# A change to a kernel

A Trainium2 kernel in Tile for eight cores. Each change is traced through the code before it is run; then its result is given, and at the end why.

## The inputs

From the reference program:

~~~python
kernel_name = 'mk_adj_preln_d2_adj_256_897faa'
~~~

The reference program's inputs, by name, type and shape, before any split over the cores:

~~~text
x: bfloat16 [64, 256, 256]
adj: bfloat16 [256, 256]
L0_gnn_W1: bfloat16 [256, 512]
L0_gnn_W2: bfloat16 [512, 1024]
L0_gnn_W3: bfloat16 [1024, 256]
L1_gnn_W1: bfloat16 [256, 128]
L1_gnn_b1: bfloat16 [128]
L1_gnn_W2: bfloat16 [128, 256]
L1_gnn_b2: bfloat16 [256]
~~~

## The kernel

This version passes the check below. Parts that the changes do not touch are left out, as marked.

~~~python
import numpy as np
from concourse.kernels.custom_comms.operand import get_peer_info
from concourse.libnrt import PhysicalAddress, physical_to_logical_core_id
from concourse import mybir, bass
f32 = mybir.dt.float32
bf = mybir.dt.bfloat16
AL = mybir.AluOpType
AF = mybir.ActivationFunctionType
AX = mybir.AxisListType
ET = mybir.EngineType
RG = [list(range(8))]
FA_, FB_, H = 32, 16, 128
LAM0 = -16.2
HL = 32.4 / (128 * FA_)
NB, ND, FD = 32, 16, 12
EPS = 1e-5
def input_shard_spec():
    return {"x": (("core_a", "core_b", "hbm"), None, None)}
def tables():
    I = np.eye(128, dtype=np.float32)
    SW = np.roll(I, 64, axis=1)
    PM = np.zeros((128, 128), np.float32)
    PS = np.zeros((128, 128), np.float32)
    SH = np.zeros((128, 128), np.float32)
    for m in range(128):
        e = m % 32
        base = 0 if m < 64 else 64
        PM[base + 2 * e, m] = PM[base + 2 * e + 1, m] = 1
        e = (m % 64) // 2
        PS[2 * e, m] = PS[2 * e + 1, m] = 1
        SH[64 + m % 64, m] = 1
    p = np.arange(128)
    lane = np.zeros((128, 8), np.float32)
    lane[:, 0] = np.where(p < 64, 1, -1)
    lane[:, 1] = (p % 2) * FB_
    lane[:, 2] = p * FA_
    fidx = np.tile(np.arange(64, dtype=np.float32) + 0.5, (128, 1))
    b0 = np.random.default_rng(0).standard_normal((1, 128)).repeat(128, 0).astype(np.float32)
    perm = np.zeros((128, 2, 128), np.float32)
    for n in range(128):
        perm[32 * (n // 64) + n % 32, (n % 64) // 32, 127 - n] = 1
    t1 = np.concatenate([SW, PM, PS, SH, b0, lane, fidx, perm.reshape(128, 256)], 1)
    thr = np.zeros((8, 128, 33), np.float32)
    for r in range(8):
        thr[r, :, :32] = 32 * r + np.arange(32)
        thr[r, :, 32] = 32 * r + (p % 64) // 2
    return I, np.ascontiguousarray(t1), np.ascontiguousarray(thr.reshape(8 * 128, 33))
class Gen:
    def __init__(self, g):
        self.g = g
        self.done = False
    def step(self, n=1):
        for _ in range(n):
            if self.done:
                return
            try:
                next(self.g)
            except StopIteration:
                self.done = True
    def drain(self):
        while not self.done:
            self.step()
def ln_units(tc, p, src, dst, b, nm):
    nc = tc.nc
    A, G = nc.scalar, nc.gpsimd
    st = p.tile([128, 2, 4], f32, name=f"st{nm}{b}", tag="lnst", bufs=3)
    for t in range(2):
        jk = p.tile([128, 256], bf, name=f"jk{nm}{b}{t}", tag="lnjk", bufs=2)
        A.activation(jk[:], src[:, b, t, :], AF.Copy, accum_out=st[:, t, 0:1])
        yield
    G.tensor_scalar(st[:, :, 1], st[:, :, 0], -1.0 / 256, None, AL.mult)
    yield
    for t in range(2):
        jk = p.tile([128, 256], bf, name=f"jq{nm}{b}{t}", tag="lnjk", bufs=2)
        A.activation(jk[:], src[:, b, t, :], AF.Square, bias=st[:, t, 1:2], accum_out=st[:, t, 2:3])
        yield
    G.tensor_scalar(st[:, :, 2], st[:, :, 2], 1.0 / 256, EPS, AL.mult, AL.add)
    yield
    A.activation(st[:, :, 3], st[:, :, 2], AF.Sqrt)
    rs = p.tile([128, 2, 2], f32, name=f"rs{nm}{b}", tag="lnrs", bufs=3)
    nc.vector.reciprocal(rs[:, :, 0], st[:, :, 3])
    G.tensor_tensor(rs[:, :, 1], rs[:, :, 0], st[:, :, 1], AL.mult)
    yield
    for t in range(2):
        A.activation(dst[:, b, t, :], src[:, b, t, :], AF.Relu, bias=rs[:, t, 1:2], scale=rs[:, t, 0:1])
        yield
def l0_gen(tc, p, bank, x, x1, wT, Ws, h, hn):
    nc = tc.nc
    P, A, V, G = nc.tensor, nc.scalar, nc.vector, nc.gpsimd
    W1, W2, W3 = Ws
    yield from ln_units(tc, p, x, h, 0, "a")
    yield from ln_units(tc, p, x, h, 1, "a")
    for bp in range(4):
        g2 = p.tile([128, 4, 2, 256], bf, name=f"g2_{bp}", tag="g2", bufs=2)
        for b2 in range(2):
            b = 2 * bp + b2
            g1 = p.tile([128, 2, 256], bf, name=f"g1_{b}", tag="g1", bufs=2)
            ps = bank()
            for ft in range(2):
                for t in range(2):
                    P.matmul(ps[:, 256 * ft:256 * ft + 256], h[:, b, t, 128 * ft:128 * ft + 128], wT[:, t, :], start=t == 0, stop=t == 1)
                yield
            A.activation(g1[:].rearrange("p a b -> p (a b)"), ps[:], AF.Copy)
            yield
            h1 = p.tile([128, 2, 512], bf, name=f"h1_{b}", tag="h1", bufs=2)
            for nt in range(2):
                ps = bank()
                for ft in range(2):
                    P.matmul(ps[:], g1[:, ft, 128 * nt:128 * nt + 128], W1[:, ft, :], start=ft == 0, stop=ft == 1)
                    yield
                A.activation(h1[:, nt, :], ps[:], AF.Relu)
            yield
            for hp in range(2):
                ps = bank()
                for k in range(2):
                    ht = 2 * hp + k
                    for t in range(2):
                        P.matmul(ps[:, 256 * k:256 * k + 256], h1[:, t, 128 * ht:128 * ht + 128], wT[:, t, :], start=t == 0, stop=t == 1)
                    yield
                A.activation(g2[:, 2 * hp:2 * hp + 2, b2, :], ps[:].rearrange("p (a b) -> p a b", a=2), AF.Copy)
        h2 = p.tile([128, 8, 512], bf, name=f"h2_{bp}", tag="h2", bufs=2)
        lnx = []
# ... lines 123 to 135 left out
        pm = p.tile([128, 2, 2, 256], bf, name=f"pm_{bp}", tag="pm", bufs=2)
# ... lines 137 to 145 left out
        for nt in range(2):
# ... lines 147 to 150 left out
            xo = p.tile([128, 2, 256], f32, name=f"xo{bp}{nt}", tag="xo", bufs=2)
# ... lines 152 to 156 left out
def lanczos(tc, p, q, Bm, WN, AV, RN, S, D2A, E2, nlam, QS, ident, psy, psd, psc, psf, Ib, psk, hook):
    nc = tc.nc
    V, A, G, P = nc.vector, nc.scalar, nc.gpsimd, nc.tensor
    NJ = 256
    F = nlam.shape[-1]
    Bms = [Bm, p.tile([128, 2, 256], f32, name="Bm2")]
    NE = p.tile([128, 256], f32, name="NEc")
# ... lines 164 to 167 left out
    Wr = p.tile([NB, 256], f32, name="Wr")
    Yr = [p.tile([NB, 128], f32, name=f"Yr{c}") for c in range(2)]
    Fs = [p.tile([128, 256], f32, name=f"Fs{c}") for c in range(2)]
    fold = None
    chain = {"r": None}
    def chain_prep(k):
        A.activation(QS[:, k % 32, :], nlam, AF.Identity, bias=D2A[:, k:k + 1])
        if k:
            G.tensor_scalar(NE[:, k:k + 1], E2[:, k - 1:k], -1.0, None, AL.mult)
    def chain_step(k):
        Q = QS[:, k % 32, :]
        if k:
            V.scalar_tensor_tensor(Q, chain["r"][:], NE[:, k:k + 1], Q, AL.mult, AL.add)
        if k < NJ - 1:
            r = q.tile([128, F], f32, name="rch")
            V.reciprocal(r[:], Q)
            chain["r"] = r
        KC = 512 // F
        if k % KC == KC - 1:
            mk = q.tile([128, 512], bf, name="mkc")
            k0 = (k + 1 - KC) % 32
            G.tensor_scalar(mk[:], QS[:, k0:k0 + KC, :].rearrange("p k f -> p (k f)"), 0.0, None, AL.is_lt)
            chain["mk"] = (mk, k)
    def chain_count():
        mk, k = chain.pop("mk")
        P.matmul(psk, Ib[:], mk[:], start=k == 512 // F - 1, stop=k == NJ - 1)
    for j in range(NJ):
        y = psy[0]
        cc = psc
# ... lines 197 to 204 left out
        N = Bms[cur]
# ... lines 206 to 211 left out
        Y = q.tile([128, 64], f32, name="Y")
# ... lines 213 to 215 left out
        h = q.tile([128, 2], f32, name="h")
        if nw > 0 and not last:
            for c in range(2):
                junk = q.tile([128, 96], f32, name="junk")
# ... lines 220 to 222 left out
        if not last:
            wn = q.tile([128, 2], f32, name="wn")
# ... lines 225 to 238 left out
        if fold is not None:
            st = (j - fold[1]) // 2 if (j - fold[1]) % 2 else -1
            a0, a1 = fold
            if st in (0, 1):
# ... lines 243 to 246 left out
                if st == 0:
                    for c in range(2):
                        A.activation(Wr[:].rearrange("a (g c i) -> a c g i", g=4, c=2)[:, c], tp[:, 128 * c:128 * c + 128].rearrange("a (g i) -> a g i", g=4), AF.Copy)
                else:
                    for c in range(2):
                        A.activation(Yr[c][:], tp[:, 128 * c:128 * c + 128], AF.Copy)
            elif st in (2, 3, 4, 5):
                c = (st - 2) // 2
                hs = slice(128 * (st % 2), 128 * (st % 2) + 128)
                P.matmul(psf[:, hs], Yr[c][:], Wr[:, hs], start=True, stop=True)
                A.activation(Fs[c][:, hs], psf[:, hs], AF.Copy)
                G.tensor_tensor(Bms[1 - cur][:, c, hs], Bms[cur][:, c, hs], Fs[c][:, hs], AL.add)
        if "mk" in chain and chain["mk"][1] < j - 2:
            chain_count()
        if not last:
            wx = AV[:, :, j + 1]
            hx = Yc if nw == 0 else h[:]
            if norm:
                wy = q.tile([128, 2], f32, name="wy")
                V.scalar_tensor_tensor(wy[:], wn[:], d2, hx, AL.mult, AL.add)
                V.tensor_scalar(wx, wy[:], S[:, j:j + 1], None, AL.mult)
            else:
                V.scalar_tensor_tensor(wx, wn[:], d2, hx, AL.mult, AL.add)
        if j >= 2:
            chain_step(j - 2)
        A.activation(D2A[:, j:j + 1], d2, AF.Copy, scale=rn)
        chain_prep(j)
        hook(j, "busy" if fold is not None and (j - fold[1]) % 2 else "end")
        if fold is not None and j - fold[1] == FD - 1:
            lo = fold[1]
            cur = 1 - cur
            fold = None
        if (j + 1) % NB == 0 and j + 1 <= NJ - NB:
            fold = (j + 1 - NB, j + 1)
    for k in (NJ - 2, NJ - 1):
        if "mk" in chain:
            chain_count()
        chain_step(k)
    chain_count()
def teig(tc, p, q, pp, K, d, e2, psk, fillh):
    nc = tc.nc
    V, A, G, P = nc.vector, nc.scalar, nc.gpsimd, nc.tensor
    V.tensor_scalar(e2[:, 0:255], e2[:, 0:255], 1e-24, None, AL.max)
    e = p.tile([128, 256], f32, name="e_")
    A.activation(e[:, 0:255], e2[:, 0:255], AF.Sqrt)
    NE = p.tile([128, H], f32, name="NE")
    ND_ = p.tile([128, H], f32, name="ND_")
    EE = p.tile([128, H + 1], f32, name="EE")
    V.memset(NE[:], 0.0)
    V.memset(EE[:], 0.0)
    V.tensor_scalar(NE[0:64, 1:H], e2[0:64, 0:H - 1], -1.0, None, AL.mult)
    V.tensor_scalar(NE[64:128, 1:H], e2[64:128, 254:127:-1], -1.0, None, AL.mult)
    V.tensor_copy(EE[0:64, 1:H], e[0:64, 0:H - 1])
    V.tensor_copy(EE[64:128, 1:H], e[64:128, 254:127:-1])
    V.tensor_scalar(ND_[0:64, :], d[0:64, 0:H], -1.0, None, AL.mult)
    V.tensor_scalar(ND_[64:128, :], d[64:128, 255:127:-1], -1.0, None, AL.mult)
    thr = K["thr"]
    def sturm(lam, F, nm):
        St = p.tile([128, H, F], f32, name="St" + nm)
        r = [p.tile([128, F], f32, name=f"r{k}" + nm) for k in range(2)]
        for k in range(0, H, 32):
            (V if k == 0 else G).tensor_tensor(St[:, k:k + 32, :], lam[:].unsqueeze(1).broadcast_to([128, 32, F]), ND_[:, k:k + 32].unsqueeze(2).broadcast_to([128, 32, F]), AL.add)
        ps = pp.tile([128, 512], f32, name="cnt", tag="bankA")
        KC = 512 // F
        mk = [q.tile([128, 512], bf, name="mk") for _ in range(H // KC)]
        for k in range(H):
            if k > 0:
                V.scalar_tensor_tensor(St[:, k, :], r[(k - 1) % 2][:], NE[:, k:k + 1], St[:, k, :], AL.mult, AL.add)
            if k < H - 1:
                V.reciprocal(r[k % 2][:], St[:, k, :])
            fillh()
            if k % KC == KC - 1:
                c = k // KC
                V.tensor_scalar(mk[c][:], St[:, c * KC:(c + 1) * KC, :].rearrange("p k f -> p (k f)"), 0.0, None, AL.is_gt)
                P.matmul(ps[:], K["Ib"][:], mk[c][:], start=c == 0, stop=c == H // KC - 1)
        cn = p.tile([128, F], f32, name="cn" + nm)
        V.tensor_reduce(cn[:], ps[:].rearrange("p (k f) -> p f k", f=F), AX.X, AL.add)
        lb = p.tile([128, 2, F], f32, name="lb" + nm)
        V.tensor_scalar(lb[:, 0, :], St[:, H - 1, :], 0.0, None, AL.is_gt)
        V.tensor_tensor(lb[:, 0, :], cn[:], lb[:, 0, :], AL.subtract)
        V.tensor_copy(lb[:, 1, :], St[:, H - 1, :])
        pb = pp.tile([128, 2 * F], f32, name="pb", tag="bankB")
        P.matmul(pb[:], K["SH"], lb[:].rearrange("p a f -> p (a f)"), start=True, stop=True)
        rl = p.tile([128, F], f32, name="rl" + nm)
        V.reciprocal(rl[:], St[:, H - 1, :])
        V.tensor_scalar(rl[:], rl[:], e2[:, 127:128], None, AL.mult)
        V.tensor_tensor(rl[:], pb[:, F:2 * F], rl[:], AL.subtract)
        V.tensor_scalar(rl[:], rl[:], 0.0, None, AL.is_gt)
        V.tensor_tensor(cn[:], cn[:], rl[:], AL.add)
        V.tensor_tensor(cn[:], cn[:], pb[:, 0:F], AL.add)
        return St, cn
    cn = p.tile([128, FA_], f32, name="cnA")
    V.tensor_reduce(cn[:], psk.rearrange("p (k f) -> p f k", f=FA_), AX.X, AL.add)
    cmp = p.tile([128, 32, FA_], bf, name="cmp")
    V.tensor_tensor(cmp[:], cn[:].unsqueeze(1).broadcast_to([128, 32, FA_]), thr.unsqueeze(2).broadcast_to([128, 32, FA_]), AL.is_le)
    red = p.tile([128, 32], f32, name="red")
    V.tensor_reduce(red[:], cmp[:], AX.X, AL.add)
    pm = pp.tile([128, 1], f32, name="pm", tag="bankB")
    rep = p.tile([128, 128], f32, name="rep")
    V.tensor_copy(rep[:].rearrange("p (a e b) -> p a e b", a=2, e=32), red[:].unsqueeze(1).unsqueeze(3).broadcast_to([128, 2, 32, 2]))
    P.matmul(pm[:], rep[:], K["ones"][:], start=True, stop=True)
    sc = p.tile([128, 4], f32, name="sc")
    V.tensor_scalar(sc[:, 0:1], pm[:], HL, LAM0 - 0.5 * HL, AL.mult, AL.add)
    V.memset(sc[:, 1:2], HL / (2 * FB_))
    lamB = p.tile([128, FB_], f32, name="lamB")
    V.tensor_scalar(lamB[:], K["fidx"][:, 0:FB_], K["lane"][:, 1:2], sc[:, 1:2], AL.add, AL.mult)
    V.tensor_scalar(lamB[:], lamB[:], sc[:, 0:1], None, AL.add)
    StB, cnB = sturm(lamB, FB_, "B")
    thl = K["thl"]
    le = p.tile([128, FB_], f32, name="le")
    ne = p.tile([128, 1], f32, name="ne")
    V.memset(le[:], 0.0)
    V.tensor_scalar(le[0:64, :], cnB[0:64, :], thl[0:64, :], None, AL.is_le)
    V.tensor_reduce(ne[:], le[:], AX.X, AL.add)
    pn = pp.tile([128, 1], f32, name="pn", tag="bankB")
    P.matmul(pn[:], K["PS"], ne[:], start=True, stop=True)
    nx = p.tile([128, 1], f32, name="nx")
    V.tensor_scalar(nx[:], pn[:], -1.0, 0.0, AL.add, AL.max)
    V.tensor_scalar(nx[:], nx[:], 0.5, K["lane"][:, 1:2], AL.add, AL.subtract)
    sel = p.tile([128, FB_], f32, name="sel")
    V.tensor_scalar(sel[:], K["fidx"][:, 0:FB_], nx[:], None, AL.is_equal)
    sm = p.tile([128, H, FB_], f32, name="sm")
    V.tensor_tensor(sm[:], StB[:], sel[:].unsqueeze(1).broadcast_to([128, H, FB_]), AL.mult)
    ss = p.tile([128, H], f32, name="ss")
    V.tensor_reduce(ss[:], sm[:], AX.X, AL.add)
    px = pp.tile([128, H], f32, name="px", tag="bankB")
    P.matmul(px[:], K["PM"], ss[:], start=True, stop=True)
    r = p.tile([128, H], f32, name="rr")
    V.reciprocal(r[:], px[:])
    cf = p.tile([128, H + 1], f32, name="cf")
    V.memset(cf[:], 0.0)
    V.tensor_tensor(cf[:, 1:H], EE[:, 1:H], r[:, 0:H - 1], AL.mult)
    qv = p.tile([128, 2], f32, name="qv")
    V.tensor_scalar(qv[:, 0:1], px[:, H - 1:H], -1.0, None, AL.mult)
    pq = pp.tile([128, 1], f32, name="pq", tag="bankC")
    P.matmul(pq[:], K["SW"], qv[:, 0:1], start=True, stop=True)
    det = p.tile([128, 4], f32, name="det")
    V.tensor_scalar(det[:, 0:1], pq[:], qv[:, 0:1], e2[:, 127:128], AL.mult, AL.subtract)
    V.tensor_scalar(det[:, 0:1], det[:, 0:1], 1e-12, None, AL.add)
    V.reciprocal(det[:, 1:2], det[:, 0:1])
    SC = 1e-3
    V.tensor_scalar(det[:, 2:3], pq[:], det[:, 1:2], SC, AL.mult, AL.mult)
    V.tensor_scalar(det[:, 3:4], e[:, 127:128], det[:, 1:2], SC, AL.mult, AL.mult)
    rs = p.tile([128, H], f32, name="rs")
    V.tensor_scalar(rs[:], r[:], -SC, None, AL.mult)
    b = K["b0"]
    for it in range(4):
        y = p.tile([128, H], f32, name=f"y{it}")
        V.tensor_tensor_scan(y[:], cf[:, 0:H], b, 0.0, AL.mult, AL.add)
        pY = pp.tile([128, 1], f32, name="pY", tag="bankC")
        P.matmul(pY[:], K["SW"], y[:, H - 1:H], start=True, stop=True)
        wv = p.tile([128, H], f32, name=f"wv{it}")
        V.tensor_tensor(wv[:], rs[:], y[:], AL.mult)
        zz = p.tile([128, H], f32, name=f"zz{it}")
        u = p.tile([128, 1], f32, name=f"u{it}")
        V.tensor_scalar(u[:], pY[:], det[:, 3:4], None, AL.mult)
        V.scalar_tensor_tensor(zz[:, H - 1:H], y[:, H - 1:H], det[:, 2:3], u[:], AL.mult, AL.subtract)
        V.tensor_tensor_scan(zz[:, H - 2::-1], cf[:, H - 1:0:-1], wv[:, H - 2::-1], zz[:, H - 1:H], AL.mult, AL.add)
        b = zz[:]
    return b
def lu_gen(tc, p, ps, WN, RN, ident, perm, sgn):
    nc = tc.nc
    V, A, G, P = nc.vector, nc.scalar, nc.gpsimd, nc.tensor
    M = p.tile([128, 160], f32, name="Mlu")
    sq = p.tile([128, 32], f32, name="sqlu")
    Vr = p.tile([128, 32], f32, name="Vrlu")
    GT = p.tile([128, 128], f32, name="GTlu")
    G.tensor_copy(M[:, 0:128], ident)
    for k in range(128):
        i = k % 32
        if i == 0:
            for c in range(2):
                P.matmul(ps[:, 0:32], perm[:, c, :], WN[:, c, k:k + 32], start=c == 0, stop=c == 1)
            if k:
                P.transpose(ps[:, 32:160], M[:, 0:128], ident)
            A.activation(sq[:], RN[:, k:k + 32], AF.Sqrt)
            A.activation(Vr[:], ps[:, 0:32], AF.Copy, scale=-1.0)
            if k:
                A.activation(GT[:], ps[:, 32:160], AF.Copy)
            yield
            dst = Vr[:] if k else M[:, 128:160]
            G.tensor_tensor(dst, Vr[:], sq[:], AL.mult)
            yield
            yield
            if k:
                P.matmul(ps[:, 0:32], GT[:], Vr[:], start=True, stop=True)
                A.activation(M[:, 128:160], ps[:, 0:32], AF.Copy)
                yield
                yield
                yield
        lo = 127 - k
        n = 160 - lo
        R = ps[:, 0:n]
        pv = 128 + i - lo
        P.matmul(R, ident[:, 127 - k:128 - k].broadcast_to([128, 128]), M[:, lo:160], start=True, stop=True)
        if k == 127:
            A.activation(sgn[:], R[:, pv:pv + 1], AF.Sign)
            break
        sg = p.tile([128, 4], f32, name=f"sg{k}", tag="sg", bufs=3)
        Rs = p.tile([128, 160], f32, name=f"Rs{k}", tag="Rs", bufs=3)
        A.activation(sg[:, 0:1], R[:, pv:pv + 1], AF.Sign)
        A.activation(Rs[:, 0:n], R, AF.Copy, scale=-1.0)
        A.activation(sg[:, 1:2], R[:, pv:pv + 1], AF.Identity, scale=sg[:, 0:1], bias=1.0)
        yield
        V.reciprocal(sg[:, 2:3], sg[:, 1:2])
        G.tensor_scalar(sg[:, 3:4], M[:, 128 + i:129 + i], sg[:, 2:3], sg[:, 0:1], AL.mult, AL.mult)
        yield
        V.scalar_tensor_tensor(M[:, lo:160], Rs[:, 0:n], sg[:, 3:4], M[:, lo:160], AL.mult, AL.add)
        yield
def kernel(tc, ins, outs):
    nc = tc.nc
    V, A, G, P = nc.vector, nc.scalar, nc.gpsimd, nc.tensor
# ... lines 459 to 464 left out
    with tc.sbuf_pool(name="g", bufs=1) as p, tc.psum_pool(name="ps", bufs=1) as pp:
        A0 = p.tile([128, 2, 256], bf, name="A0")
        Ap = p.tile([128, 2, 256], bf, name="Ap")
# ... lines 468 to 470 left out
            nc.scalar.dma_start(out=Ap[32 * g:32 * g + 32], in_=adj[64 * g:64 * g + 64, :].rearrange("(c i) m -> i c m", c=2))
        tI = p.tile([128, 128], f32, name="tI")
        nc.gpsimd.dma_start(out=tI[:], in_=tid[:, :])
        tab = p.tile([128, 7 * 128 + 8 + 64], f32, name="tab")
        K = {"I": tI[:]}
        for i, k in enumerate(("SW", "PM", "PS", "SH", "b0")):
            K[k] = tab[:, 128 * i:128 * i + 128]
        K["lane"] = tab[:, 640:648]
        K["fidx"] = tab[:, 648:712]
        perm = tab[:, 712:968].rearrange("p (c m) -> p c m", c=2)
        thrT = p.tile([128, 33], f32, name="thrT")
        nc.sync.dma_start(out=thrT[:], in_=thrd[bass.ds(pid * 128, 128), :])
        K["thr"] = thrT[:, 0:32]
        K["thl"] = thrT[:, 32:33]
        ones = p.tile([128, 1], f32, name="ones")
        V.memset(ones[:], 1.0)
        K["ones"] = ones
        Ib = p.tile([128, 128], bf, name="Ib")
        V.tensor_copy(Ib[:], K["I"])
        K["Ib"] = Ib
        x = p.tile([128, 8, 2, 256], bf, name="x")
        nc.sync.dma_start(out=x[:], in_=ins["x"][:, :, :].rearrange("b (p t) f -> p b t f", t=2))
        nc.gpsimd.dma_start(out=tab[:], in_=t1d[:, :])
        W1 = p.tile([128, 2, 512], bf, name="W1")
        W2 = p.tile([128, 4, 1024], bf, name="W2")
        W3 = p.tile([128, 8, 256], bf, name="W3")
# ... lines 497 to 499 left out
        V1 = p.tile([128, 2, 128], bf, name="V1")
        V2 = p.tile([128, 256], bf, name="V2")
        b1c = p.tile([128, 1], bf, name="b1c")
        b2r = p.tile([128, 256], bf, name="b2r")
        nc.sync.dma_start(out=V1[:], in_=ins["L1_gnn_W1"][:, :].rearrange("(a p) n -> p a n", p=128))
        nc.sync.dma_start(out=V2[:], in_=ins["L1_gnn_W2"][:, :])
        nc.sync.dma_start(out=b1c[:], in_=ins["L1_gnn_b1"][:].unsqueeze(1))
        nc.sync.dma_start(out=b2r[:], in_=ins["L1_gnn_b2"][:].unsqueeze(0).broadcast_to([128, 256]))
        b1f = p.tile([128, 1], f32, name="b1f")
        V.tensor_copy(b1f[:], b1c[:])
        x1 = p.tile([128, 8, 2, 256], f32, name="x1")
        h = p.tile([128, 8, 2, 256], bf, name="h")
        hn = h
        W = p.tile([128, 2, 256], f32, name="W")
        AV = p.tile([128, 2, 256], f32, name="AV")
        RN = p.tile([128, 256], f32, name="RN")
        S = p.tile([128, 256], f32, name="S")
        E2 = p.tile([128, 256], f32, name="E2")
        warm = p.tile([128, 2], f32, name="warm")
        V.memset(warm[:], 1.0)
        A.activation(warm[:, 1:2], warm[:, 0:1], AF.Sqrt)
        D2A = p.tile([128, 256], f32, name="D2A")
        Bm = p.tile([128, 2, 256], f32, name="Bm")
        sgn = p.tile([128, 1], f32, name="sgn")
        wT = p.tile([128, 2, 256], bf, name="wT")
        u_own = p.tile([128, 2, 32], bf, name="u_own")
        uall = p.tile([128, 8, 64], bf, name="uall")
        with tc.sbuf_pool(name="s0", bufs=1) as s0:
            banks = [0]
            def bank():
                banks[0] += 1
                return pp.tile([128, 512], f32, name=f"bk{banks[0]}", tag=f"l0_{banks[0] % 2}")
            psy = [pp.tile([128, 64], f32, name=f"psy{k}", tag=f"psy{k}") for k in range(1)]
            psd = pp.tile([128, 16], f32, name="psd", tag="psd")
            psk = pp.tile([128, 512], f32, name="psk", tag="psk")
            psc = pp.tile([128, 512], f32, name="psc", tag="psc")
            psf = pp.tile([128, 512], f32, name="psf", tag="psf")
            psl = pp.tile([128, 256], f32, name="psl", tag="psl")
            for t in range(2):
                tp = bank()
                tpb = pp.tile([128, 256], bf, name=f"tpb{t}", tag=f"l0_{t}")
                for t2 in range(2):
                    P.transpose(tpb[:, 128 * t2:128 * t2 + 128], A0[:, t2, :].rearrange("p (m u) -> p u m", u=2)[:, t, :], Ib[:])
                A.activation(wT[:, t, :], tpb[:], AF.Square)
            An = s0.tile([128, 2, 256], f32, name="An")
            for t in range(2):
                V.tensor_copy(An[:, t, :].rearrange("p (c g i) -> p g c i", g=4, c=2), A0[:, t, :].rearrange("p (g c i) -> p g c i", g=4, c=2))
            As = s0.tile([128, 2, 256], f32, name="As")
            dg = s0.tile([128, 10], f32, name="dg")
            jk = s0.tile([128, 2, 128], f32, name="jk")
            I4 = K["I"].rearrange("p (g i) -> p g i", g=4)
            Af = s0.tile([128, 2, 256], f32, name="Af")
            A.activation(Af[:], Ap[:], AF.Copy)
            for c in range(2):
                V.tensor_tensor(jk[:, c, :].rearrange("p (g i) -> p g i", g=4), Af[:, c, :].rearrange("p (g c i) -> p c g i", g=4, c=2)[:, c], I4, AL.mult)
            V.tensor_reduce(dg[:, 2:4], jk[:], AX.X, AL.add)
            for c in range(2):
                ta = bank()
                for t in range(2):
                    P.transpose(ta[:, 128 * t:128 * t + 128], An[:, t, 128 * c:128 * c + 128], K["I"])
                V.tensor_tensor(As[:, c, :].rearrange("p (m t) -> p t m", t=2), Af[:, c, :].rearrange("p (m t) -> p t m", t=2), ta[:, 0:256].rearrange("p (t m) -> p t m", t=2), AL.add)
            V.tensor_reduce(dg[:, 0:2], As[:], AX.X, AL.add)
            V.tensor_tensor(dg[:, 0:2], dg[:, 0:2], dg[:, 2:4], AL.subtract)
            V.tensor_scalar(dg[:, 8:10], dg[:, 0:2], 1e-30, None, AL.max)
            V.tensor_scalar(dg[:, 4:6], dg[:, 0:2], 0.0, None, AL.is_gt)
            A.activation(dg[:, 6:8], dg[:, 8:10], AF.Sqrt)
            V.reciprocal(dg[:, 2:4], dg[:, 6:8])
            V.tensor_tensor(dg[:, 2:4], dg[:, 2:4], dg[:, 4:6], AL.mult)
            dr = bank()
            for c in range(2):
                P.matmul(dr[:, 0:256].rearrange("p (g c i) -> p c g i", g=4, c=2)[:, c], dg[:, 2 + c:3 + c].broadcast_to([128, 128]), I4, start=True, stop=True)
            V.tensor_scalar(dg[:, 6:8], dg[:, 2:4], 8.0, None, AL.mult)
            for c in range(2):
                V.scalar_tensor_tensor(Bm[:, c, :], As[:, c, :], dg[:, 6 + c:7 + c], dr[:, 0:256], AL.mult, AL.mult)
            g0 = Gen(l0_gen(tc, s0, bank, x, x1, wT, (W1, W2, W3), h, hn))
            lu = Gen(lu_gen(tc, s0, psl, W, RN, K["I"], perm, sgn))
            with tc.sbuf_pool(name="r", bufs=3) as q, tc.manual_schedule(engines={ET.PE, ET.DVE, ET.Activation}):
                nlam = s0.tile([128, FA_], f32, name="nlam")
                G.tensor_scalar(nlam[:], K["fidx"][:, 0:FA_], K["lane"][:, 2:3], -HL, AL.add, AL.mult)
                G.tensor_scalar(nlam[:], nlam[:], -LAM0, None, AL.add)
                QS = s0.tile([128, 32, FA_], f32, name="QS")
                def hook(j, w):
                    odd = j % 2 == 1
                    if w == "dve":
                        if j >= 34 and odd:
                            lu.step(1)
                    else:
                        if j >= 34:
                            lu.step(1)
                        if w == "end" and j >= 4 and (j < 34 or odd):
                            g0.step(1)
                lanczos(tc, s0, q, Bm, W, AV, RN, S, D2A, E2, nlam[:], QS, K["I"], psy, psd, psc, psf, Ib, psk[:], hook)
            WT = p.tile([128, 2, 256], f32, name="WT")
            Wrev = s0.tile([128, 2, 128], f32, name="Wrev")
            G.tensor_copy(Wrev[:], W[:, :, 255:127:-1])
            for hf in range(2):
                wb = bank()
                for c in range(2):
                    P.transpose(wb[:, 128 * c:128 * c + 128], (W[:, c, 0:128] if hf == 0 else Wrev[:, c, :]), K["I"])
                    A.activation(WT[:, hf, :].rearrange("k (g c i) -> k c g i", g=4, c=2)[:, c], wb[:, 128 * c:128 * c + 128].rearrange("k (g i) -> k g i", g=4), AF.Copy, scale=-1.0)
            with tc.sbuf_pool(name="s1", bufs=1) as s1, tc.sbuf_pool(name="q1", bufs=3) as q1:
                class PT:
                    def tile(self, sh, dt, name, tag):
                        return pp.tile(sh, dt, name=name, tag={"bankA": "psy0", "bankB": "psc", "bankC": "psd"}[tag])
                ppt = PT()
                def fillh():
                    g0.step(2)
                    lu.step(1)
                z = teig(tc, s1, q1, ppt, K, D2A, E2, psk[:], fillh)
                lu.drain()
                g0.drain()
                zj = s1.tile([128, 128], f32, name="zj")
                nn = s1.tile([128, 8], f32, name="nn")
                V.tensor_tensor_reduce(zj[:], z, z, scale=1.0, scalar=0.0, op0=AL.mult, op1=AL.add, accum_out=nn[:, 0:1])
                V.tensor_copy(nn[:, 1:2], z[:, 127:128])
                pz = pp.tile([128, 2], f32, name="pz", tag="psd")
                P.matmul(pz[:], K["SW"], nn[:, 0:2], start=True, stop=True)
                V.tensor_tensor(nn[:, 2:3], nn[:, 0:1], pz[:, 0:1], AL.add)
                V.reciprocal(nn[:, 3:4], nn[:, 2:3])
                A.activation(nn[:, 2:3], nn[:, 3:4], AF.Sqrt)
                V.tensor_tensor(nn[:, 4:5], nn[:, 1:2], pz[:, 1:2], AL.subtract)
                V.tensor_scalar(nn[:, 4:5], nn[:, 4:5], K["lane"][:, 0:1], sgn[:], AL.mult, AL.mult)
                V.tensor_scalar(nn[:, 5:6], nn[:, 4:5], 0.0, 2.0, AL.is_gt, AL.mult)
                V.scalar_tensor_tensor(nn[:, 5:6], nn[:, 5:6], -1.0, nn[:, 2:3], AL.add, AL.mult)
                sq = s1.tile([128, 256], f32, name="sqr")
                A.activation(sq[:], RN[:], AF.Sqrt)
                zs = s1.tile([128, 128], f32, name="zs")
                V.scalar_tensor_tensor(zs[0:64, :], z[0:64, :], nn[0:64, 5:6], sq[0:64, 0:128], AL.mult, AL.mult)
                V.scalar_tensor_tensor(zs[64:128, :], z[64:128, :], nn[64:128, 5:6], sq[64:128, 255:127:-1], AL.mult, AL.mult)
                zp = pp.tile([128, 128], f32, name="zp", tag="psc")
                P.transpose(zp[:], zs[:], K["I"])
                Zt = s1.tile([128, 2, 32], f32, name="Zt")
                V.tensor_copy(Zt[:], zp[:].rearrange("k (a e) -> k a e", a=2)[:, :, 0:32])
                up = pp.tile([128, 2, 32], f32, name="up", tag="psf")
# ... lines 634 to 641 left out
        with tc.sbuf_pool(name="s2", bufs=1) as s2:
            tags = ["psy0", "psl", "psd", "psc", "psf", "psk", "l0_0", "l0_1"]
            cnt = [0]
            def bk():
                cnt[0] += 1
                return pp.tile([128, 512], f32, name=f"f{cnt[0]}", tag=tags[cnt[0] % 8])
            U = s2.tile([128, 2, 256], bf, name="U")
            V.tensor_copy(U[:].rearrange("p t (r e) -> p t r e", r=8), uall[:].rearrange("p r (t e) -> p t r e", t=2))
            UT = s2.tile([128, 2, 256], bf, name="UT")
            for et in range(2):
                tb = pp.tile([128, 256], bf, name=f"utb{et}", tag=f"l0_{et}")
# ... lines 653 to 655 left out
            ob = s2.tile([128, 8, 2, 256], bf, name="ob")
            every = s2.tile([128, 4, 8, 1024], bf, name="every")
            for bp in range(4):
                ag = s2.tile([128, 2, 2, 256], bf, name=f"ag{bp}", tag="ag", bufs=2)
# ... lines 660 to 669 left out
                hh = s2.tile([128, 512], bf, name=f"hh{bp}", tag="hh", bufs=2)
                A.activation(hh[:], ps[:], AF.Relu, bias=b1f[:])
                o = s2.tile([128, 2, 2, 256], bf, name=f"o{bp}", tag="o", bufs=2)
# ... lines 673 to 700 left out
~~~

## The check

Each version is built for the chip and then run in the instruction-level simulator with its race detector on. The run must end, and the outputs must be finite and agree with the reference within bounds. A version can fail by a data race, a semaphore race, a deadlock, NaN or inf, wrong values, a read of memory that it has not written, or a refusal by the build. The simulator fills memory that was never written with NaN and refuses most reads of bytes that still belong to an earlier tile. Tile gives a tile its slot at its first write; tiles of one tag take their slots in the order in which the code first writes them, while other ready work may be reordered; a deadlock over slots is found when the kernel is built. The race detector takes semaphore waits and drains, with what follows from them, as order. Queue order serves between TensorE's matmuls and transposes, except in the row-tile case below; on another engine it does not order a compute instruction's write after an earlier compute instruction's read, whatever the distance. It also counts as data races, when nothing orders them, two engines on one PSUM bank and 32-partition quadrant, reads included; two matmuls from different row tiles of one tiling mode into one bank and quadrant; and two Pool instructions in which different Q7 cores both read or both write the same 16 partitions, the cores being counted from each operand's start partition. A wait on an engine's compute instruction covers its earlier compute instructions. Most reads of SBUF or PSUM bytes last written under another tensor's name are refused, padding included.

## Change 1, to the kernel above

~~~diff
--- before.py
+++ after.py
@@ -9,7 +9,7 @@
 AX = mybir.AxisListType
 ET = mybir.EngineType
 RG = [list(range(8))]
-FA_, FB_, H = 32, 16, 128
+FA_, FB_, H = 32, 8, 128
 LAM0 = -16.2
 HL = 32.4 / (128 * FA_)
 NB, ND, FD = 32, 16, 12
@@ -39,7 +39,8 @@
     perm = np.zeros((128, 2, 128), np.float32)
     for n in range(128):
         perm[32 * (n // 64) + n % 32, (n % 64) // 32, 127 - n] = 1
-    t1 = np.concatenate([SW, PM, PS, SH, b0, lane, fidx, perm.reshape(128, 256)], 1)
+    DF = I - np.eye(128, k=1, dtype=np.float32)
+    t1 = np.concatenate([SW, PM, PS, SH, b0, lane, fidx, perm.reshape(128, 256), DF], 1)
     thr = np.zeros((8, 128, 33), np.float32)
     for r in range(8):
         thr[r, :, :32] = 32 * r + np.arange(32)
@@ -78,6 +79,7 @@
     yield
     A.activation(st[:, :, 3], st[:, :, 2], AF.Sqrt)
     rs = p.tile([128, 2, 2], f32, name=f"rs{nm}{b}", tag="lnrs", bufs=3)
+    yield
     nc.vector.reciprocal(rs[:, :, 0], st[:, :, 3])
     G.tensor_tensor(rs[:, :, 1], rs[:, :, 0], st[:, :, 1], AL.mult)
     yield
@@ -286,72 +288,111 @@
 def teig(tc, p, q, pp, K, d, e2, psk, fillh):
     nc = tc.nc
     V, A, G, P = nc.vector, nc.scalar, nc.gpsimd, nc.tensor
-    V.tensor_scalar(e2[:, 0:255], e2[:, 0:255], 1e-24, None, AL.max)
-    e = p.tile([128, 256], f32, name="e_")
-    A.activation(e[:, 0:255], e2[:, 0:255], AF.Sqrt)
+    F = FB_
+    thr = K["thr"]
+    cn = p.tile([128, FA_], f32, name="cnA")
+    V.tensor_reduce(cn[:], psk.rearrange("p (k f) -> p f k", f=FA_), AX.X, AL.add)
+    G.tensor_scalar(e2[:, 0:255], e2[:, 0:255], 1e-24, None, AL.max)
     NE = p.tile([128, H], f32, name="NE")
     ND_ = p.tile([128, H], f32, name="ND_")
     EE = p.tile([128, H + 1], f32, name="EE")
-    V.memset(NE[:], 0.0)
-    V.memset(EE[:], 0.0)
-    V.tensor_scalar(NE[0:64, 1:H], e2[0:64, 0:H - 1], -1.0, None, AL.mult)
-    V.tensor_scalar(NE[64:128, 1:H], e2[64:128, 254:127:-1], -1.0, None, AL.mult)
-    V.tensor_copy(EE[0:64, 1:H], e[0:64, 0:H - 1])
-    V.tensor_copy(EE[64:128, 1:H], e[64:128, 254:127:-1])
-    V.tensor_scalar(ND_[0:64, :], d[0:64, 0:H], -1.0, None, AL.mult)
-    V.tensor_scalar(ND_[64:128, :], d[64:128, 255:127:-1], -1.0, None, AL.mult)
-    thr = K["thr"]
-    def sturm(lam, F, nm):
-        St = p.tile([128, H, F], f32, name="St" + nm)
-        r = [p.tile([128, F], f32, name=f"r{k}" + nm) for k in range(2)]
-        for k in range(0, H, 32):
-            (V if k == 0 else G).tensor_tensor(St[:, k:k + 32, :], lam[:].unsqueeze(1).broadcast_to([128, 32, F]), ND_[:, k:k + 32].unsqueeze(2).broadcast_to([128, 32, F]), AL.add)
-        ps = pp.tile([128, 512], f32, name="cnt", tag="bankA")
-        KC = 512 // F
-        mk = [q.tile([128, 512], bf, name="mk") for _ in range(H // KC)]
-        for k in range(H):
-            if k > 0:
-                V.scalar_tensor_tensor(St[:, k, :], r[(k - 1) % 2][:], NE[:, k:k + 1], St[:, k, :], AL.mult, AL.add)
-            if k < H - 1:
-                V.reciprocal(r[k % 2][:], St[:, k, :])
-            fillh()
-            if k % KC == KC - 1:
-                c = k // KC
-                V.tensor_scalar(mk[c][:], St[:, c * KC:(c + 1) * KC, :].rearrange("p k f -> p (k f)"), 0.0, None, AL.is_gt)
-                P.matmul(ps[:], K["Ib"][:], mk[c][:], start=c == 0, stop=c == H // KC - 1)
-        cn = p.tile([128, F], f32, name="cn" + nm)
-        V.tensor_reduce(cn[:], ps[:].rearrange("p (k f) -> p f k", f=F), AX.X, AL.add)
-        lb = p.tile([128, 2, F], f32, name="lb" + nm)
-        V.tensor_scalar(lb[:, 0, :], St[:, H - 1, :], 0.0, None, AL.is_gt)
-        V.tensor_tensor(lb[:, 0, :], cn[:], lb[:, 0, :], AL.subtract)
-        V.tensor_copy(lb[:, 1, :], St[:, H - 1, :])
-        pb = pp.tile([128, 2 * F], f32, name="pb", tag="bankB")
-        P.matmul(pb[:], K["SH"], lb[:].rearrange("p a f -> p (a f)"), start=True, stop=True)
-        rl = p.tile([128, F], f32, name="rl" + nm)
-        V.reciprocal(rl[:], St[:, H - 1, :])
-        V.tensor_scalar(rl[:], rl[:], e2[:, 127:128], None, AL.mult)
-        V.tensor_tensor(rl[:], pb[:, F:2 * F], rl[:], AL.subtract)
-        V.tensor_scalar(rl[:], rl[:], 0.0, None, AL.is_gt)
-        V.tensor_tensor(cn[:], cn[:], rl[:], AL.add)
-        V.tensor_tensor(cn[:], cn[:], pb[:, 0:F], AL.add)
-        return St, cn
-    cn = p.tile([128, FA_], f32, name="cnA")
-    V.tensor_reduce(cn[:], psk.rearrange("p (k f) -> p f k", f=FA_), AX.X, AL.add)
-    cmp = p.tile([128, 32, FA_], bf, name="cmp")
-    V.tensor_tensor(cmp[:], cn[:].unsqueeze(1).broadcast_to([128, 32, FA_]), thr.unsqueeze(2).broadcast_to([128, 32, FA_]), AL.is_le)
-    red = p.tile([128, 32], f32, name="red")
-    V.tensor_reduce(red[:], cmp[:], AX.X, AL.add)
-    pm = pp.tile([128, 1], f32, name="pm", tag="bankB")
-    rep = p.tile([128, 128], f32, name="rep")
-    V.tensor_copy(rep[:].rearrange("p (a e b) -> p a e b", a=2, e=32), red[:].unsqueeze(1).unsqueeze(3).broadcast_to([128, 2, 32, 2]))
-    P.matmul(pm[:], rep[:], K["ones"][:], start=True, stop=True)
+    e = p.tile([128, 256], f32, name="e_")
+    G.memset(NE[:], 0.0)
+    G.memset(EE[:], 0.0)
+    G.tensor_scalar(NE[0:64, 1:H], e2[0:64, 0:H - 1], -1.0, None, AL.mult)
+    G.tensor_scalar(NE[64:128, 1:H], e2[64:128, 254:127:-1], -1.0, None, AL.mult)
+    G.tensor_scalar(ND_[0:64, :], d[0:64, 0:H], -1.0, None, AL.mult)
+    G.tensor_scalar(ND_[64:128, :], d[64:128, 255:127:-1], -1.0, None, AL.mult)
+    NEp = NE[:].rearrange("p (k u) -> p u k", u=2)
+    NDp = ND_[:].rearrange("p (k u) -> p u k", u=2)
+    pf = pp.tile([128, FA_], f32, name="pf", tag="bankB")
+    P.matmul(pf[:], K["DF"], cn[:], start=True, stop=True)
+    M = p.tile([128, 128], f32, name="Mle")
+    V.tensor_scalar(M[:].rearrange("p (a e b) -> p a e b", a=2, e=32), thr.unsqueeze(1).unsqueeze(3).broadcast_to([128, 2, 32, 2]), cn[:, 0:1], None, AL.is_ge)
+    df = p.tile([128, FA_ + 1], f32, name="df")
+    G.memset(df[:, FA_:FA_ + 1], float(FA_))
+    V.tensor_copy(df[:, 0:FA_], pf[:])
+    C = p.tile([128, H // 2, 2, 2, F], f32, name="Cst")
+    A1 = p.tile([128, H // 2, F], f32, name="A1st")
+    A.activation(C[:, :, 0, 0, :], NEp[:, 0].unsqueeze(2).broadcast_to([128, H // 2, F]), AF.Copy)
+    A.activation(e[:, 0:255], e2[:, 0:255], AF.Sqrt)
+    pm = pp.tile([128, FA_ + 1], f32, name="pm", tag="bankC")
+    P.matmul(pm[:], M[:], df[:], start=True, stop=True)
     sc = p.tile([128, 4], f32, name="sc")
-    V.tensor_scalar(sc[:, 0:1], pm[:], HL, LAM0 - 0.5 * HL, AL.mult, AL.add)
-    V.memset(sc[:, 1:2], HL / (2 * FB_))
-    lamB = p.tile([128, FB_], f32, name="lamB")
-    V.tensor_scalar(lamB[:], K["fidx"][:, 0:FB_], K["lane"][:, 1:2], sc[:, 1:2], AL.add, AL.mult)
-    V.tensor_scalar(lamB[:], lamB[:], sc[:, 0:1], None, AL.add)
-    StB, cnB = sturm(lamB, FB_, "B")
+    jl = p.tile([128, FA_], f32, name="jl")
+    V.tensor_scalar(jl[:], pm[:, 0:FA_], K["thl"], None, AL.is_le)
+    V.tensor_reduce(sc[:, 1:2], jl[:], AX.X, AL.add)
+    V.tensor_scalar(sc[:, 0:1], pm[:, FA_:FA_ + 1], sc[:, 1:2], HL, AL.add, AL.mult)
+    V.tensor_scalar(sc[:, 0:1], sc[:, 0:1], LAM0 - (0.5 + FA_) * HL, None, AL.add)
+    lam = p.tile([128, F], f32, name="lamB")
+    V.tensor_scalar(lam[:], K["lamo"], sc[:, 0:1], None, AL.add)
+    St = p.tile([128, 8, 18, F], f32, name="St")
+    G.memset(St[:, 0, 0, :], 0.0)
+    G.memset(St[:, 0, 1, :], 1.0)
+    for a, b, E in ((0, 8, V), (8, 24, G), (24, 40, G), (40, 64, G)):
+        lb_ = lam[:].unsqueeze(1).broadcast_to([128, b - a, F])
+        E.tensor_tensor(C[:, a:b, 1, 0, :], lb_, NDp[:, 0, a:b].unsqueeze(2).broadcast_to([128, b - a, F]), AL.add)
+        E.tensor_tensor(A1[:, a:b, :], lb_, NDp[:, 1, a:b].unsqueeze(2).broadcast_to([128, b - a, F]), AL.add)
+        E.tensor_tensor(C[:, a:b, 0, 1, :], A1[:, a:b, :], C[:, a:b, 0, 0, :], AL.mult)
+        E.tensor_tensor(C[:, a:b, 1, 1, :], A1[:, a:b, :], C[:, a:b, 1, 0, :], AL.mult)
+        E.tensor_tensor(C[:, a:b, 1, 1, :], C[:, a:b, 1, 1, :], NEp[:, 1, a:b].unsqueeze(2).broadcast_to([128, b - a, F]), AL.add)
+    ps = pp.tile([128, 512], f32, name="cnt", tag="bankA")
+    G.tensor_copy(EE[0:64, 1:H], e[0:64, 0:H - 1])
+    G.tensor_copy(EE[64:128, 1:H], e[64:128, 254:127:-1])
+    def count(b):
+        sg = q.tile([128, 17, F], bf, name="sgs")
+        A.activation(sg[:], St[:, b, 1:18, :], AF.Sign)
+        pr = q.tile([128, 16, F], bf, name="prs")
+        G.tensor_tensor(pr[:], sg[:, 1:17, :], sg[:, 0:16, :], AL.mult)
+        return pr
+    prs = {}
+    for k in range(H // 2):
+        b, m = divmod(k, 8)
+        T = q.tile([128, 2, 2, F], f32, name="Tst")
+        if k == 0:
+            prev = St[:, 0, 0:2, :]
+        else:
+            b0_, m0 = divmod(k - 1, 8)
+            prev = St[:, b0_, 2 * m0 + 2:2 * m0 + 4, :]
+        V.tensor_tensor(T[:], C[:, k], prev.unsqueeze(2).broadcast_to([128, 2, 2, F]), AL.mult)
+        V.tensor_tensor(St[:, b, 2 * m + 2:2 * m + 4, :], T[:, 0], T[:, 1], AL.add)
+        if b < 7:
+            if m == 3:
+                mx = q.tile([128, F], f32, name="mxs")
+                G.tensor_tensor(mx[:], St[:, b, 8, :], St[:, b, 9, :], AL.abs_max)
+                G.tensor_scalar(mx[:], mx[:], 1e-30, 1e8, AL.max, AL.mult)
+            if m == 5:
+                rc = q.tile([128, F], f32, name="rcs")
+                V.reciprocal(rc[:], mx[:])
+                G.tensor_tensor(C[:, k + 3].rearrange("p i o f -> p (i o) f"), C[:, k + 3].rearrange("p i o f -> p (i o) f"), rc[:].unsqueeze(1).broadcast_to([128, 4, F]), AL.mult)
+            if m == 7:
+                G.tensor_tensor(St[:, b + 1, 0:2, :], St[:, b, 16:18, :], rc[:].unsqueeze(1).broadcast_to([128, 2, F]), AL.mult)
+        if b and m == 1:
+            prs[b - 1] = count(b - 1)
+        if b and m == 5:
+            P.matmul(ps[:, 0:16 * F], K["Ib"][:], prs.pop(b - 1)[:].rearrange("p k f -> p (k f)"), start=b == 1, stop=False)
+        fillh()
+    pr = count(7)
+    ql = p.tile([128, 2, F], f32, name="ql")
+    V.reciprocal(ql[:, 1, :], St[:, 7, 16, :])
+    V.tensor_tensor(ql[:, 1, :], ql[:, 1, :], St[:, 7, 17, :], AL.mult)
+    rl = p.tile([128, F], f32, name="rl")
+    V.reciprocal(rl[:], ql[:, 1, :])
+    V.tensor_scalar(rl[:], rl[:], e2[:, 127:128], None, AL.mult)
+    P.matmul(ps[:, 0:16 * F], K["Ib"][:], pr[:].rearrange("p k f -> p (k f)"), start=False, stop=True)
+    gq = p.tile([128, F], f32, name="gq")
+    V.tensor_scalar(gq[:], ql[:, 1, :], 0.0, None, AL.is_gt)
+    cn2 = p.tile([128, F], f32, name="cn2")
+    V.tensor_reduce(cn2[:], ps[:, 0:16 * F].rearrange("p (k f) -> p f k", f=F), AX.X, AL.add)
+    cnB = p.tile([128, F], f32, name="cnB")
+    V.tensor_scalar(cnB[:], cn2[:], 0.5, 64.0, AL.mult, AL.add)
+    V.tensor_tensor(ql[:, 0, :], cnB[:], gq[:], AL.subtract)
+    pb = pp.tile([128, 2 * F], f32, name="pb", tag="bankB")
+    P.matmul(pb[:], K["SH"], ql[:].rearrange("p a f -> p (a f)"), start=True, stop=True)
+    V.tensor_tensor(rl[:], pb[:, F:2 * F], rl[:], AL.subtract)
+    V.scalar_tensor_tensor(cnB[:], rl[:], 0.0, cnB[:], AL.is_gt, AL.add)
+    V.tensor_tensor(cnB[:], cnB[:], pb[:, 0:F], AL.add)
+    fillh()
     thl = K["thl"]
     le = p.tile([128, FB_], f32, name="le")
     ne = p.tile([128, 1], f32, name="ne")
@@ -365,19 +406,24 @@
     V.tensor_scalar(nx[:], nx[:], 0.5, K["lane"][:, 1:2], AL.add, AL.subtract)
     sel = p.tile([128, FB_], f32, name="sel")
     V.tensor_scalar(sel[:], K["fidx"][:, 0:FB_], nx[:], None, AL.is_equal)
-    sm = p.tile([128, H, FB_], f32, name="sm")
-    V.tensor_tensor(sm[:], StB[:], sel[:].unsqueeze(1).broadcast_to([128, H, FB_]), AL.mult)
-    ss = p.tile([128, H], f32, name="ss")
-    V.tensor_reduce(ss[:], sm[:], AX.X, AL.add)
-    px = pp.tile([128, H], f32, name="px", tag="bankB")
-    P.matmul(px[:], K["PM"], ss[:], start=True, stop=True)
+    sm = p.tile([128, 8, 18, F], f32, name="sm")
+    ss = p.tile([128, 8, 18], f32, name="ss")
+    V.tensor_tensor(sm[:].rearrange("p b s f -> p (b s) f"), St[:].rearrange("p b s f -> p (b s) f"), sel[:].unsqueeze(1).broadcast_to([128, 144, F]), AL.mult)
+    V.tensor_reduce(ss[:].rearrange("p b s -> p (b s)"), sm[:].rearrange("p b s f -> p (b s) f"), AX.X, AL.add)
+    px = pp.tile([128, 8, 18], f32, name="px", tag="bankB")
+    P.matmul(px[:].rearrange("p b s -> p (b s)"), K["PM"], ss[:].rearrange("p b s -> p (b s)"), start=True, stop=True)
+    fillh()
+    r0 = p.tile([128, 8, 16], f32, name="rr0")
+    V.reciprocal(r0[:], px[:, :, 2:18])
     r = p.tile([128, H], f32, name="rr")
-    V.reciprocal(r[:], px[:])
+    V.tensor_tensor(r[:].rearrange("p (b s) -> p b s", b=8), r0[:], px[:, :, 1:17], AL.mult)
+    qp = p.tile([128, 1], f32, name="qp")
+    V.reciprocal(qp[:], r[:, H - 1:H])
     cf = p.tile([128, H + 1], f32, name="cf")
     V.memset(cf[:], 0.0)
     V.tensor_tensor(cf[:, 1:H], EE[:, 1:H], r[:, 0:H - 1], AL.mult)
     qv = p.tile([128, 2], f32, name="qv")
-    V.tensor_scalar(qv[:, 0:1], px[:, H - 1:H], -1.0, None, AL.mult)
+    V.tensor_scalar(qv[:, 0:1], qp[:], -1.0, None, AL.mult)
     pq = pp.tile([128, 1], f32, name="pq", tag="bankC")
     P.matmul(pq[:], K["SW"], qv[:, 0:1], start=True, stop=True)
     det = p.tile([128, 4], f32, name="det")
@@ -391,6 +437,7 @@
     V.tensor_scalar(rs[:], r[:], -SC, None, AL.mult)
     b = K["b0"]
     for it in range(4):
+        fillh()
         y = p.tile([128, H], f32, name=f"y{it}")
         V.tensor_tensor_scan(y[:], cf[:, 0:H], b, 0.0, AL.mult, AL.add)
         pY = pp.tile([128, 1], f32, name="pY", tag="bankC")
@@ -471,12 +518,15 @@
             nc.scalar.dma_start(out=Ap[32 * g:32 * g + 32], in_=adj[64 * g:64 * g + 64, :].rearrange("(c i) m -> i c m", c=2))
         tI = p.tile([128, 128], f32, name="tI")
         nc.gpsimd.dma_start(out=tI[:], in_=tid[:, :])
-        tab = p.tile([128, 7 * 128 + 8 + 64], f32, name="tab")
+        tab = p.tile([128, 8 * 128 + 8 + 64], f32, name="tab")
         K = {"I": tI[:]}
         for i, k in enumerate(("SW", "PM", "PS", "SH", "b0")):
             K[k] = tab[:, 128 * i:128 * i + 128]
         K["lane"] = tab[:, 640:648]
         K["fidx"] = tab[:, 648:712]
+        K["DF"] = tab[:, 968:1096]
+        lamo = p.tile([128, FB_], f32, name="lamo")
+        K["lamo"] = lamo[:]
         perm = tab[:, 712:968].rearrange("p (c m) -> p c m", c=2)
         thrT = p.tile([128, 33], f32, name="thrT")
         nc.sync.dma_start(out=thrT[:], in_=thrd[bass.ds(pid * 128, 128), :])
@@ -571,6 +621,7 @@
             V.tensor_scalar(dg[:, 6:8], dg[:, 2:4], 8.0, None, AL.mult)
             for c in range(2):
                 V.scalar_tensor_tensor(Bm[:, c, :], As[:, c, :], dg[:, 6 + c:7 + c], dr[:, 0:256], AL.mult, AL.mult)
+            V.tensor_scalar(lamo[:], K["fidx"][:, 0:FB_], K["lane"][:, 1:2], HL / (2 * FB_), AL.add, AL.mult)
             g0 = Gen(l0_gen(tc, s0, bank, x, x1, wT, (W1, W2, W3), h, hn))
             lu = Gen(lu_gen(tc, s0, psl, W, RN, K["I"], perm, sgn))
             with tc.sbuf_pool(name="r", bufs=3) as q, tc.manual_schedule(engines={ET.PE, ET.DVE, ET.Activation}):
~~~

### Trace

1. Inventory.
- `FB_` goes 16→8, so `lane[:,1]`, the fine grid and `sel` change size.
- `t1` gains `DF`, columns 968..1095. `tab` widens by 128 floats.
- `ln_units` gains a `yield` between the Sqrt and the reciprocal.
- `teig` changes:
  - e2, NE, ND_, EE preparation moves from V to G.
  - The coarse count uses `pf` (tag bankB→psc), `M`, `df`, `pm` (bankC→psd).
  - The Sturm ratios become a two-step polynomial recurrence in `C`, `A1`, `St[128,8,18,8]`, with `T`, `mx`, `rc`, `sgs`, `prs` in q1 (bufs=3).
  - The count matmul `ps` uses psy0, columns 0..127.
  - `px` becomes [128,8,18]. `r`, `qp`, `qv` derive from it.
  - `fillh()` is called from more places.
- `lamo` is a new tile in `p`.

2. Table columns: 5·128=640, +8=648, +64=712, +256=968, +128=1096. The tile is 8·128+72=1096. `K["DF"] = tab[:, 968:1096]` fits, and `tab` is filled by `dma_start(out=tab[:], in_=t1d[:, :])`. The declaration of `t1d` is in left-out lines 459-464; nothing is assumed about it. `lamo` is written from `fidx` and `lane` before lanczos and read in teig under its own name.

3. Does the extra yield hurt slots? `rs` takes its slot at the reciprocal, after the yield, and `lnrs` has 3 buffers. The sequential users (`yield from`) hold one at a time. The users near `lnx = []` are left out.

4. Coarse count. `DF` has +1 at (m,m) and −1 at (m−1,m), so `pf[m]=cn[m]-cn[m-1]`, with `pf[0]=cn[0]`. `M[p,m]=thr[e]>=cn[p,0]`, e=(m%64)//2 through the a,e,b order. Because counts rise with p, `M` is a prefix in p and `pm[m,0:32]` telescopes to the last accepted row of `cn`; column 32 is 32·np. `jl` counts entries ≤ `thl`, which is 32r+(p%64)//2, the same e. Then (32np+c)·HL+LAM0−32.5·HL equals the old (32(np−1)+c)·HL+LAM0−0.5·HL. The first grid point lies at the bottom of the range, with a count not above any threshold, so np≥1. The values are small integers, exact in fp32. Equal on monotone counts.

5. Recurrence. `C[i,o]`: C00=NE, C10=lam−d, C01=A1·NE, C11=A1·C10+NE of the odd index. `T[:,0]+T[:,1]` gives p_n and p_{n+1}. First trip k=0: prev=St[0,0:2]=(0,1), both memset; slots 2,3 are written. k=1: prev=St[0,2:4]. k=8: divmod(7,8)=(0,7), prev=St[0,16:18]. k=63: writes St[7,16:18]. Is the scaling consistent? At b=0,m=5 `C[:, k + 3]` is C[8], multiplied by rc, so St[1,2:4] is scaled although prev is unscaled; at m=7 `St[:, b + 1, 0:2]` gets the same scaled pair. Consistent.

6. Is any part of St unwritten when `sm` reads all 144 slots? Slots 2..17 come from the loop for every b; slots 0,1 come from memset at b=0 and from the m==7 line for b=1..7. C: V covers 0..7, G covers 8..23, 24..39, 40..63; C00 is filled by the activation for all 64. All are covered.

7. Overflow or underflow? `mx` at m=3 uses slots 8,9, just written, times 1e8. With factors near 30, eight steps give about 6.5e11; a next-block start is about 6.5e3, slot 16 near 3e27, mx near 4e23. With factors near 0.5 the start settles near 4e-11 and the values stay above about 1e-16. The reciprocals stay finite, away from an exact zero pivot.

8. Signs: 17 signs, 16 products per block, 128 in all; sum = pos−neg, so 0.5·sum+64 is the positive count, matching the old `is_gt` count. `ps` starts at b==1 with block 0, goes on through block 6, and ends with `count(7)`, stop=True. Eight matmuls accumulate in one bank with one start. Each `prs` tile lives from m=1 to m=5, under three buffers.

9. The tail: ql1=St17/St16 is the last pivot; cnB−gq, the SH matmul and `is_gt` then add match the old order, with ql0 taken before cnB is updated. `r`=p_{n-1}/p_n is the inverse pivot; `qp`=1/r[127] replaces the old px[127]. r0 is SBUF and px is PSUM, so that instruction has one PSUM tensor input, which the Trainium skill's PSUM page allows for VectorE.

10. PSUM tags: psc is first written by pf, pb, pn, px, zp in code order, each read before the next (pf by `df`, pb by rl and cnB). psd: pm, pq, pY, pz; psy0: ps. No tile needs a later one to release, so no slot cycle. No GpSimd instruction touches PSUM: df's copy, jl and cn2 are all V.

11. Pool instructions at partition 64: `G.memset(NE[:], 0.0)` then `NE[64:128, 1:H]`. Counted from the operand's start, partitions 64..79 belong to core 4 in the memset and core 0 in the second. Both write, and the Trainium skill's GPSIMD page says consecutive Pool instructions are no barrier between cores, so a completion wait is needed. These are overlapping writes of one tile, and the e2 read follows `G.tensor_scalar(e2...)`, which writes e2: dependencies that Tile tracks (RAW, WAW) and gives semaphores to. EE's memset and copies are alike.

12. Is there a read–read pair with no dependency? e2 is read at full height by the max and from 64 by NE; the wait on the max's write separates them and covers earlier Pool reads of E2. d[0:64] and d[64:128] are disjoint, as are the e halves; no printed Pool line in teig reads d or e at full height. Later full reads of NE and ND_ follow their writes. Among the accesses to one tensor, no unordered pair is visible.

13. Legality: `C[:, k]` and prev broadcast are partition plus three dims, as is the `M` pattern. `abs_max` runs on GpSimd as a tensor_tensor; the Trainium skill does not say it is barred. Pool's rearranged `C[:, k + 3]` is contiguous. The new two-input V instructions start both inputs at partition 0.

14. Space: out go St 8192, sm 8192, cmp 2048, rep 512 and mk 3·1024; in come C 8192, A1 2048, St 4608, sm 4608, M 512, r0 512, ss 576 and small q1 tiles of roughly 2 KiB. Net growth, tab included, is about 1 KiB; the total cannot be formed from the printed lines.

15. Accuracy: the final shift is now within HL/32≈0.00025 instead of half that. Four inverse iterations shrink the neighbour by (offset/gap)^4; a gap of several 1e-3 is harmless, a very narrow one is weaker. `nx` and `fidx` still match exactly one lane: 0.5..7.5, offset 8.

16. Weighing: no certain fault was found. The riskiest new accesses are the Pool writes from partition 64 over a full-height memset, closed by the tracked WAW on `NE` and `EE`; next come the coarser fine grid and the unscaled-to-scaled handover, closed by the paired `rc` lines. The forecast is a pass, with residual doubt on values and Pool ordering.

Verdict before the run: it passes the check (chance of passing: 75 in 100).

### Result

The version was refused by the build.

~~~text
AssertionError: tensor_tensor on nc.gpsimd: abs_max with in0 dt.float32, in1 dt.float32 and out dt.float32 has no Pool-engine datapath: with a floating-point out the Pool engine runs only pow, or add, subtract and mult on floating-point inputs (neuron-cc: NCC_IBIR766 "the Pool engine only supports pow/add/subtract/mult for float TensorTensor", or NCC_IXCG966 / NCC_IXCG083 when in0 is a 32- or 64-bit integer); use nc.vector.tensor_tensor
~~~

## Trying a fix

The message refuses `abs_max` as a `tensor_tensor` on `nc.gpsimd`, with both inputs and the output float32. With a floating-point output Pool runs only pow, add, subtract and mult there. Change 1 brings this in at `m == 3`: `G.tensor_tensor(mx[:], St[:, b, 8, :], St[:, b, 9, :], AL.abs_max)`, where `mx` and `St` are `f32` tiles. The first trip to emit it is `k == 3`, with `b == 0`. Step 13 of the trace took this operation as allowed. A repair can keep the larger magnitude of the two slots and run it on an engine that has it. The message names `nc.vector.tensor_tensor`; `St` and `mx` lie in SBUF. Every other printed `tensor_tensor` that change 1 puts on Pool uses `mult` or `add`, and needs no edit.

~~~diff
--- before.py
+++ after.py
@@ -360,5 +360,5 @@
             if m == 3:
                 mx = q.tile([128, F], f32, name="mxs")
-                G.tensor_tensor(mx[:], St[:, b, 8, :], St[:, b, 9, :], AL.abs_max)
+                V.tensor_tensor(mx[:], St[:, b, 8, :], St[:, b, 9, :], AL.abs_max)
                 G.tensor_scalar(mx[:], mx[:], 1e-30, 1e8, AL.max, AL.mult)
             if m == 5:
~~~

The refused operation moves to the Vector engine, on the same operands and tile, and both inputs start at partition 0. `mx` then goes from Vector to Pool for the floor and factor and back for the reciprocal, dependencies that Tile tracks. No tile or count is added. The refusal came while the kernel was built, so a later build limit, the space total, a Pool ordering fault or the new recurrence's values may still show; a pass remains likelier than not. Chance of passing: 72 in 100.

The patched version stopped with an error in the simulator.

~~~text
concourse.bass_interp.WorkerFailure: Worker process crashed during simulation: 1 (exit code 1), 2 (exit code 1), 3 (exit code 1), 4 (exit code 1), 5 (exit code 1), 6 (exit code 1), 7 (exit code 1), 8 (exit code 1)
Worker 1 raised NotImplementedError: DVE TensorTensor wait:S[DVE_88]>=2069 out=[dt.float32@mxs_13021_set:[[8, 128], [1, 8]]] in=[dt.float32@St_12959_set+64:[[1152, 128], [1, 8]], dt.float32@St_12959_set+72:[[1152, 128], [1, 8]]] op=AluOpType.abs_max  update:S[DVE_88]++1 layer=timed_kernel: abs_max has no VectorE implementation on trn2 (neuron-cc rejects it); use GpSimd
(The other workers' errors are in this exception's `raised`, and on stderr.)
~~~

### A second try, on top of the first

The first try's cause stands: the Pool refusal is gone and the build passed. Its patch fell short, since it moved `abs_max` to an engine without it. Worker 1 stops at a DVE TensorTensor with output `mxs_13021_set` and inputs at `St` offsets 64 and 72. With `F` = 8 these are slots 8 and 9 of block 0, so this is the `m == 3` line at `k == 3`, the one patched. The message says that `abs_max` has no VectorE implementation on trn2. Its hint to use GpSimd meets the build's refusal of the float form. A repair can build the larger magnitude from operations that Vector has. Negating with `mult` and taking `max` does so: max(-a, a), then max(-b, that), then max(b, that). No other printed line uses `abs_max`.

~~~diff
--- before.py
+++ after.py
@@ -360,5 +360,7 @@
             if m == 3:
                 mx = q.tile([128, F], f32, name="mxs")
-                V.tensor_tensor(mx[:], St[:, b, 8, :], St[:, b, 9, :], AL.abs_max)
+                V.scalar_tensor_tensor(mx[:], St[:, b, 8, :], -1.0, St[:, b, 8, :], AL.mult, AL.max)
+                V.scalar_tensor_tensor(mx[:], St[:, b, 9, :], -1.0, mx[:], AL.mult, AL.max)
+                V.tensor_tensor(mx[:], St[:, b, 9, :], mx[:], AL.max)
                 G.tensor_scalar(mx[:], mx[:], 1e-30, 1e8, AL.max, AL.mult)
             if m == 5:
~~~

The three lines give exactly the larger of the two magnitudes, so the floor, the factor and `rc` receive what the change intended. Both `mult` and `max` are ordinary arithmetic, the inputs start at partition 0, and no tile is added. The updates of `mx` in place are elementwise and tracked by Tile. Unproved so far are the rest of the recurrence, the race detector's verdict on the Pool work from partition 64, and the final values; a pass is still likelier than not. Chance of passing: 74 in 100.

The patched version passed the check.

The check passed, so the three lines run where both forms with `abs_max` were refused, and the values agree within the bounds; the patched version was not run on a chip. The patch cures the fault and keeps the larger of the two magnitudes. It moves this small piece of work from Pool to three Vector instructions, each waiting for the result of the one before. No other printed place needs mending.

## Why change 1 failed

Whether an operation exists is settled for each engine, instruction and data type, and here by two messages: the build's for Pool, the simulator's for Vector on trn2. With float32 tensors neither offers `abs_max` as a `tensor_tensor`, so here it is composed. Before the change no printed line needed it: `sturm` carried ratios, one reciprocal a step, and rescaled nothing by a magnitude.

On a chip. The build refuses this version, so no program exists and nothing reaches a chip.

The trace in hindsight. Step 13 went wrong. It reached the exact operation and cleared it because no bar had been found. The printed diff offered a warning: every other Pool `tensor_tensor` in `teig` uses `AL.mult` or `AL.add`, and `abs_max` appears nowhere in the printed earlier code on any engine. A new pairing of operation and engine deserved an open doubt. The first try repeated the slip when it took the operation to Vector on the word of the refusal.

Step 16 then ranked the Pool write order and the grid as the main risks and left the operation out. The patched version passed with both as they were.

Step 15 is also off: with `FB_` at 8 the two lanes of a pair hold 16 fine points, HL/16 apart, and `nx` picks the last point whose count is not above the threshold. The shift can therefore lie up to a whole step from the eigenvalue, HL/16 or about 0.0005, not HL/32. The old step was HL/32, so the doubling that the step states holds.

Step 7's magnitudes are estimates, and one is put on the wrong slot: sixteen steps of 30 from a start of 6.5e3 in slot 1 give about 3e27 in slot 17, while slot 16 is near 9e25. Its conclusion stands. Its slots for `mx`, 8 and 9, are also those of the patched version.

To carry over. When a change puts a `tensor_tensor` on GpSimd with a floating-point output, check its operation against the short list the builder's message gives: pow, or add, subtract and mult on floating-point inputs. An operation new to a kernel is not cleared by having found no bar, nor by a message that names another engine: that engine's support is a question of its own. Operations the kernel already runs there, such as `mult` and `max` on Vector, are the safer parts to build from.
